# A change to a kernel

A Trainium2 kernel in Tile. Each change is traced through the code before it is run; then its result is given, and at the end why.

## The inputs

From the reference program:

~~~python
kernel_name = 'mk_conv_preact_d4_conv_nchw32_28bf94'
~~~

The reference program's inputs, by name, type and shape:

~~~text
x: float32 [16, 32, 128, 128]
L0_conv_A_a: float32 [128, 128]
L0_conv_A_m: float32 [128, 128]
L0_conv_beta: float32 [3]
L0_conv_W_add: float32 [128, 128]
L0_conv_W_mod: float32 [128, 128]
L0_conv_W1: float32 [128, 256]
L0_conv_b1: float32 [128]
L0_conv_w2: float32 [128]
L0_conv_b2: float32 [1]
L1_conv_offset_conv_w: float32 [18, 32, 3, 3]
L1_conv_offset_conv_b: float32 [18]
L1_conv_gn_offset_w: float32 [18]
L1_conv_gn_offset_b: float32 [18]
L1_conv_in_proj_w: float32 [36, 9]
L1_conv_conv1d_w: float32 [18, 4]
L1_conv_conv1d_b: float32 [18]
L1_conv_x_proj_w: float32 [33, 18]
L1_conv_dt_proj_w: float32 [18, 1]
L1_conv_dt_proj_b: float32 [18]
L1_conv_A_log: float32 [18, 16]
L1_conv_A_b_log: float32 [18, 16]
L1_conv_D_ssm: float32 [18]
L1_conv_out_proj_w: float32 [9, 18]
L1_conv_altho: float32 []
L1_conv_dsc_w: float32 [32, 32, 9, 1]
L1_conv_dsc_b: float32 [32]
L1_conv_gn_w: float32 [32]
L1_conv_gn_b: float32 [32]
L2_conv_weight: float32 [32, 32, 3, 3]
L2_conv_bias: float32 [32]
L3_conv_conv1_w: float32 [32, 160, 3, 3]
L3_conv_conv1_b: float32 [32]
L3_conv_conv2_w: float32 [32, 32, 3, 3]
L3_conv_conv2_b: float32 [32]
L3_conv_conv3_w: float32 [32, 32, 3, 3]
L3_conv_conv3_b: float32 [32]
L3_conv_conv4_w: float32 [32, 32, 3, 3]
L3_conv_conv4_b: float32 [32]
L3_conv_conv5_w: float32 [32, 32, 3, 3]
L3_conv_conv5_b: float32 [32]
L3_conv_conv6_w: float32 [32, 32, 3, 3]
L3_conv_conv6_b: float32 [32]
L3_conv_conv7_w: float32 [32, 32, 3, 3]
L3_conv_conv7_b: float32 [32]
L3_conv_deconv1_w: float32 [32, 32, 2, 2]
L3_conv_deconv1_b: float32 [32]
L3_conv_deconv2_w: float32 [32, 32, 2, 2]
L3_conv_deconv2_b: float32 [32]
L3_conv_deconv3_w: float32 [32, 32, 2, 2]
L3_conv_deconv3_b: float32 [32]
~~~

## The kernel

This version passes the check below. Parts that the changes do not touch are left out, as marked.

~~~python
import math
from contextlib import ExitStack
import numpy as np
import concourse.bass as bass
import concourse.tile as tile
from concourse import mybir
from concourse._compat import with_exitstack
F32 = mybir.dt.float32
AF = mybir.ActivationFunctionType
ALU = mybir.AluOpType
AX = mybir.AxisListType
PSUM = bass.MemoryType.PSUM
DRAM = bass.MemoryType.DRAM
P = 128
B, T, HW = 16, 32, 128
L = HW * HW
NG = B // 4
EPS = 1e-5
K9 = 9
DI = 18
NS = 16
CH = 512
def load(nc, pool, ap, tag):
    t = pool.tile(list(ap.shape), F32, name=tag, tag=tag)
    nc.sync.dma_start(t, ap)
    return t
def rstd_of(nc, pool, var, n, m, tag):
    r = pool.tile([n, m], F32, name=tag, tag=tag)
    nc.vector.tensor_scalar_add(r, var, EPS)
    nc.scalar.activation(r, r, AF.Sqrt)
    nc.vector.reciprocal(r, r)
    return r
def group_stats(nc, pool, psum, mv, avg, n, tag):
    pm = psum.tile([n, 2], F32, name=tag + "_pm", tag="gst")
    nc.tensor.matmul(pm[:, 0:1], avg, mv[:, 0:1], start=True, stop=True)
    mean = pool.tile([n, 1], F32, name=tag + "_m", tag="gs_m")
    nc.vector.tensor_copy(mean, pm[:, 0:1])
    d = pool.tile([n, 1], F32, name=tag + "_d", tag="gs_d")
    nc.vector.tensor_sub(d, mv[:, 0:1], mean)
    nc.vector.tensor_mul(d, d, d)
    nc.vector.tensor_add(d, d, mv[:, 1:2])
    pv = psum.tile([n, 2], F32, name=tag + "_pv", tag="gst")
    nc.tensor.matmul(pv[:, 0:1], avg, d, start=True, stop=True)
    return mean, pv[:, 0:1]
def pair_norm(nc, pool, psum, stats, pairavg, scale, bias, n, tag):
    mv = pool.tile([n, 2], F32, name=tag + "_mv", tag="pn_mv")
    nc.vector.bn_aggr(mv, stats)
    mean, var = group_stats(nc, pool, psum, mv, pairavg, n, tag)
    r = rstd_of(nc, pool, var, n, 1, "pn_r")
    nc.vector.tensor_copy(scale, r)
    nc.vector.tensor_scalar(bias, mean, r, -1.0, ALU.mult, ALU.mult)
def layer0(tc, w, x, x1, nb=B):
    nc = tc.nc
    with ExitStack() as ctx:
        cp = ctx.enter_context(tc.tile_pool(name="l0c", bufs=1))
        xp = ctx.enter_context(tc.tile_pool(name="l0x", bufs=2))
        wp = ctx.enter_context(tc.tile_pool(name="l0w", bufs=2))
        rp = ctx.enter_context(tc.tile_pool(name="l0r", bufs=3))
        sp = ctx.enter_context(tc.tile_pool(name="l0s", bufs=2))
        ps_s = ctx.enter_context(tc.tile_pool(name="l0ps", bufs=2, space=PSUM))
        ps_1 = ctx.enter_context(tc.tile_pool(name="l0p1", bufs=1, space=PSUM))
        xs = {}
        def fetch(b):
            xt = xp.tile([P, T, HW], F32, name="x", tag="x")
            for q in range(4):
                nc.sync.dma_start(
                    xt[:, 8 * q : 8 * q + 8],
                    x[b, 8 * q : 8 * q + 8].rearrange("t c d -> c t d"),
                )
            xs[b] = xt
# ... lines 71 to 81 left out
        zw = cp.tile([P, 63], F32, name="zw", tag="zw")
        nc.vector.memset(zw, 0.0)
        nc.sync.dma_start(zw[:, 31:32], w["w2"])
        nw2 = cp.tile([P, HW], F32, name="nw2", tag="nw2")
        nc.vector.tensor_scalar_mul(nw2, zw[:, 31:32].to_broadcast([P, HW]), -1.0)
        avg = cp.tile([P, P], F32, name="avg", tag="avg")
# ... lines 88 to 90 left out
        bm = cp.tile([P, 1], F32, name="bm", tag="bm")
# ... lines 92 to 100 left out
        def normalise(b):
            xt = xs[b]
            h = xp.tile([P, T, HW], F32, name="h", tag="h")
            sm = sp.tile([P, 16], F32, name="sm", tag="sm")
# ... lines 105 to 109 left out
            pm = ps_1.tile([P, 16], F32, name="pm", tag="tr")
            nc.tensor.matmul(pm, avg, sm, start=True, stop=True)
            nm = sp.tile([P, 16], F32, name="nm", tag="nm")
            nc.scalar.mul(nm, pm, -1.0)
            sq = sp.tile([P, 16], F32, name="sq", tag="sq")
# ... lines 115 to 119 left out
            pv = ps_1.tile([P, 16], F32, name="pv", tag="tr")
# ... lines 121 to 130 left out
        for b in range(nb):
# ... lines 132 to 135 left out
            for tt in range(T // 4):
                t0 = 4 * tt
                ptr = ps_1.tile([P, 4, HW], F32, name="ptr", tag="tr")
                for k in range(4):
                    nc.tensor.transpose(ptr[:, k], h[:, t0 + k], ident)
                hT = wp.tile([P, 4, HW], F32, name="hT", tag="hT")
                nc.scalar.copy(hT, ptr)
                hs = wp.tile([P, 4, HW], F32, name="hs", tag="hs")
# ... lines 144 to 149 left out
                pu = ps_s.tile([P, 4, HW], F32, name="pu", tag="pp")
                nc.tensor.matmul(pu, wu, hs, start=True, stop=True)
                pv = ps_s.tile([P, 4, HW], F32, name="pv", tag="pp")
                nc.tensor.matmul(pv, wv, hs, start=True, stop=True)
                su = wp.tile([P, 4, HW], F32, name="su", tag="su")
                nv = wp.tile([P, 4, HW], F32, name="nv", tag="nv")
# ... lines 156 to 159 left out
                pS = ps_s.tile([P, 4, HW], F32, name="pS", tag="pS")
                for i in range(32):
                    R = rp.tile([P, 4, 4, HW], F32, name="R", tag="R")
# ... lines 163 to 168 left out
                    for q in range(4):
                        nc.tensor.matmul(
                            pS[32 * q : 32 * q + 32], zw[:, 31 - i : 63 - i], R[:, q],
                            start=(i == 0), stop=False,
                            tile_position=(0, 32 * q), skip_group_check=True,
                        )
                for k in range(4):
# ... lines 176 to 178 left out
                G = wp.tile([P, 4, HW], F32, name="G", tag="G")
                nc.scalar.activation(G, pS, AF.Sigmoid, bias=b2)
                nc.vector.tensor_mul(G, G, aa.unsqueeze(1).to_broadcast([P, 4, HW]))
                pa = ps_1.tile([P, 4, HW], F32, name="pa", tag="pam")
                pm = ps_1.tile([P, 4, HW], F32, name="pmm", tag="pz")
                for k in range(4):
                    nc.tensor.matmul(pm[:, k], h[:, t0 + k], am, start=True, stop=True)
                mT = wp.tile([P, 4, HW], F32, name="mT", tag="mT")
# ... lines 187 to 189 left out
                aT = wp.tile([P, 4, HW], F32, name="aT", tag="aT")
                nc.scalar.copy(aT, pa)
                pz = ps_1.tile([P, 4, HW], F32, name="pz", tag="pz")
# ... lines 193 to 195 left out
                o = wp.tile([P, 4, HW], F32, name="o", tag="o")
                nc.vector.scalar_tensor_tensor(
                    o, h[:, t0 : t0 + 4], bet[:, 0:1], xt[:, t0 : t0 + 4], ALU.mult, ALU.add
                )
                nc.vector.tensor_add(o, o, pz)
                r0 = (b % 4) * T + t0
                nc.gpsimd.dma_start(
                    x1[b // 4][r0 : r0 + 4].rearrange("t (c d) -> c t d", d=HW), o
                )
                if tt == 3 and b + 1 < nb:
                    normalise(b + 1)
def clear_border(nc, t, n, m):
    nc.gpsimd.memset(t[:, 0], 0.0)
    nc.gpsimd.memset(t[:, n - 1], 0.0)
    nc.gpsimd.memset(t[:, 1 : n - 1, 0:1], 0.0)
    nc.gpsimd.memset(t[:, 1 : n - 1, m - 1 : m], 0.0)
def load_norm_padded(nc, pool, sp, psum, xg, pairavg, scale, bias, tag):
    hp = pool.tile([P, HW + 2, HW + 2], F32, name=tag, tag=tag)
    clear_border(nc, hp, HW + 2, HW + 2)
    for q in range(8):
        nc.sync.dma_start(
            hp[:, 1 + 16 * q : 17 + 16 * q, 1 : HW + 1],
            xg[:, 2048 * q : 2048 * q + 2048].rearrange("p (r c) -> p r c", c=HW),
        )
    st = sp.tile([P, 32, 6], F32, name=tag + "_st", tag="st32")
    for i in range(32):
        nc.vector.bn_stats(st[:, i], hp[:, 1 + 4 * i : 5 + 4 * i, 1 : HW + 1])
    pair_norm(nc, sp, psum, st, pairavg, scale, bias, P, tag)
    for q in range(4):
        v = hp[:, 1 + 32 * q : 33 + 32 * q, 1 : HW + 1]
        nc.vector.tensor_scalar(v, v, scale, bias, ALU.mult, ALU.add)
    return hp
def conv9(nc, ps, wt, src, r0, nr, nw):
    for t in range(9):
        dy, dx = divmod(t, 3)
        nc.tensor.matmul(
            ps, wt[:, t], src[:, r0 + dy : r0 + dy + nr, dx : dx + nw],
            start=(t == 0), stop=(t == 8),
        )
def layer1_offsets(tc, w, x1, tok, sb1, groups=range(NG)):
    nc = tc.nc
    with ExitStack() as ctx:
        cp = ctx.enter_context(tc.tile_pool(name="ac", bufs=1))
        hpool = ctx.enter_context(tc.tile_pool(name="ah", bufs=2))
        op = ctx.enter_context(tc.tile_pool(name="ao", bufs=1))
        sp = ctx.enter_context(tc.tile_pool(name="as", bufs=2))
        psum = ctx.enter_context(tc.tile_pool(name="ap", bufs=4, space=PSUM))
        psg = ctx.enter_context(tc.tile_pool(name="apg", bufs=2, space=PSUM))
        pairavg = load(nc, cp, w["pairavg"], "pairavg")
        wt = load(nc, cp, w["off_w"], "off_w")
        cols = load(nc, cp, w["off_cols"], "off_cols")
        for g in groups:
            hp = load_norm_padded(
                nc, hpool, sp, psg, x1[g], pairavg, sb1[:, g, 0:1], sb1[:, g, 1:2], "hp"
            )
            off = op.tile([40, L], F32, name="off", tag="off")
            st = sp.tile([40, 32, 6], F32, name="ost", tag="ost")
            for i in range(32):
                ps = psum.tile([40, 512], F32, name="ps", tag="ps")
                conv9(nc, ps, wt, hp, 4 * i, 4, HW)
                nc.scalar.activation(
                    off[:, 512 * i : 512 * i + 512].rearrange("p (h c r) -> p h r c", h=2, r=2),
                    ps.rearrange("p (h r c) -> p h r c", h=2, r=2),
                    AF.Identity, bias=cols[:, 0:1],
                )
                nc.vector.bn_stats(st[:, i], off[:, 512 * i : 512 * i + 512])
            sc = sp.tile([40, 1], F32, name="osc", tag="osc")
            bi = sp.tile([40, 1], F32, name="obi", tag="obi")
            pair_norm(nc, sp, psg, st, pairavg[:40, :40], sc, bi, 40, "on")
            nc.vector.tensor_mul(sc, sc, cols[:, 1:2])
            nc.vector.tensor_scalar(bi, bi, cols[:, 1:2], cols[:, 2:3], ALU.mult, ALU.add)
            for q in range(4):
                v = off[:, 4096 * q : 4096 * q + 4096]
                nc.scalar.activation(v, v, AF.Tanh, bias=bi, scale=sc)
            for b in range(4):
                r = ((4 * g + b) % 8) * K9
                nc.gpsimd.dma_start(tok[(4 * g + b) // 8][r : r + K9], off[10 * b : 10 * b + K9])
def layer1_scan(tc, w, tok, ymap, halves=(0, 1)):
    nc = tc.nc
    NR = 8 * K9
    NCH = L // CH
    with ExitStack() as ctx:
        cp = ctx.enter_context(tc.tile_pool(name="bc", bufs=1))
        wconv = load(nc, cp, w["m_in"], "m_in")
        cw = load(nc, cp, w["m_conv"], "m_conv")
        wc = cp.tile([NR, 2, 4, NR], F32, name="wc", tag="wc")
        for dh in range(2):
            nc.vector.tensor_mul(
                wc[:, dh], cw[:, dh], wconv[:, dh].unsqueeze(1).to_broadcast([NR, 4, NR])
            )
        wdt = load(nc, cp, w["m_x0"], "m_x0")
# ... lines 287 to 289 left out
        wbc = load(nc, cp, w["m_bc"], "m_bc")
        cols = load(nc, cp, w["m_cols"], "m_cols")
        wo = load(nc, cp, w["m_out"], "m_out")
        red = load(nc, cp, w["red"], "red")
# ... lines 294 to 299 left out
        a2 = cp.tile([NR, 1], F32, name="a2", tag="a2")
        nc.scalar.activation(a2, al, AF.Abs)
        nc.scalar.activation(a2, a2, AF.Exp, scale=-1.0)
        nc.vector.tensor_scalar_add(a2, a2, 1.0)
        nc.scalar.activation(a2, a2, AF.Ln)
        nc.vector.scalar_tensor_tensor(a2, al, 0.0, a2, ALU.max, ALU.add)
        nc.vector.tensor_scalar_max(a2, a2, 0.01)
        nc.vector.tensor_scalar_mul(wo, wo, a2)
        yp = ctx.enter_context(tc.tile_pool(name="by", bufs=1))
        for hb in halves:
            yacc = yp.tile([NR, L], F32, name="yacc", tag="yacc")
            with ExitStack() as c2:
                hd = c2.enter_context(tc.tile_pool(name="bh", bufs=2))
                sp = c2.enter_context(tc.tile_pool(name="bs", bufs=3))
                sst = c2.enter_context(tc.tile_pool(name="bst", bufs=2))
                dp = c2.enter_context(tc.tile_pool(name="bd", bufs=3, space=DRAM))
                ps2 = c2.enter_context(tc.tile_pool(name="bp", bufs=3, space=PSUM))
                def head(dr, c):
                    l0 = c * CH
                    yt = hd.tile([NR, CH + 6], F32, name="yt", tag="yt")
# ... lines 320 to 327 left out
                    for dh in range(2):
                        ps = ps2.tile([NR, CH], F32, name="psu", tag="mm")
# ... lines 330 to 334 left out
                        t = hd.tile([NR, CH], F32, name=f"u{dh}", tag=f"u{dh}")
                        nc.scalar.activation(t, ps, AF.Silu, bias=cols[:, dh, 0:1])
                        u.append(t)
                    for dh in range(2):
                        ps = ps2.tile([NR, CH], F32, name="psz", tag="mm")
# ... lines 340 to 342 left out
                        t = hd.tile([NR, CH], F32, name=f"z{dh}", tag=f"z{dh}")
# ... lines 344 to 346 left out
                    for i in range(2):
                        ps = ps2.tile([P, CH], F32, name="psbc", tag="mm")
# ... lines 349 to 352 left out
                        t = hd.tile([P, CH], F32, name=f"bc{i}", tag=f"bc{i}")
                        nc.scalar.copy(t, ps)
                        bc.append(t)
                    for dh in range(2):
                        ps = ps2.tile([NR, CH], F32, name="psdt", tag="mm")
# ... lines 358 to 361 left out
                        e = hd.tile([NR, CH], F32, name="e", tag="e")
                        nc.scalar.activation(e, ps, AF.Abs, bias=cols[:, dh, 1:2])
                        nc.scalar.activation(e, e, AF.Exp, scale=-1.0)
                        r = hd.tile([NR, CH], F32, name="r", tag="r")
# ... lines 366 to 369 left out
                        t = hd.tile([NR, 2, CH], F32, name=f"dt{dh}", tag=f"dt{dh}")
# ... lines 371 to 375 left out
                        m = dp.tile([NR, 2, CH], F32, name=f"dm{dh}", tag=f"dm{dh}")
# ... lines 377 to 379 left out
                for dr in range(2):
                    order = list(range(NCH)) if dr == 0 else list(range(NCH - 1, -1, -1))
                    state = sst.tile([P, DI], F32, name="state", tag="state")
                    nc.vector.memset(state, 0.0)
                    nxt = head(dr, order[0])
                    for n, c in enumerate(order):
                        yt, u, zs, dt, bc = nxt
                        gs = []
                        for dh in range(2):
                            py = ps2.tile([NR, CH], F32, name="py", tag="py")
                            for d9 in range(9):
                                d = 9 * dh + d9
                                dd = sp.tile([P, 2, CH], F32, name="dd", tag="dd", bufs=4)
# ... lines 393 to 395 left out
                                dA = sp.tile([P, CH], F32, name="dA", tag="dA")
# ... lines 397 to 399 left out
                                dB = sp.tile([P, CH], F32, name="dB", tag="dB")
                                nc.vector.tensor_mul(dB, bc[0], dd[:, 1])
                                hh = sp.tile([P, CH], F32, name="hh", tag="hh")
# ... lines 403 to 414 left out
                                hc = sp.tile([P, CH], F32, name="hc", tag="hc")
# ... lines 416 to 421 left out
                            t = hd.tile([NR, CH], F32, name=f"g{dh}", tag=f"g{dh}")
# ... lines 423 to 427 left out
                        po = ps2.tile([NR, CH], F32, name="po", tag="mm")
# ... lines 429 to 440 left out
            with tc.tile_pool(name="byt", bufs=1) as tp:
                yo = tp.tile([NR, HW, HW], F32, name="yo", tag="yo")
# ... lines 443 to 450 left out
def layer1_sample(tc, w, x1, x2, ymap, sb1, batches=range(B)):
    nc = tc.nc
    XB = 8
    HC = 4
    with ExitStack() as ctx:
        cp = ctx.enter_context(tc.tile_pool(name="cc", bufs=1))
        hpool = ctx.enter_context(tc.tile_pool(name="ch", bufs=1))
        fp = ctx.enter_context(tc.tile_pool(name="cf", bufs=4))
        yp = ctx.enter_context(tc.tile_pool(name="cy", bufs=3))
        op = ctx.enter_context(tc.tile_pool(name="co", bufs=1))
        xp = ctx.enter_context(tc.tile_pool(name="cx", bufs=1))
        sp = ctx.enter_context(tc.tile_pool(name="cs", bufs=2))
        psf = ctx.enter_context(tc.tile_pool(name="cpf", bufs=2, space=PSUM))
        pso = ctx.enter_context(tc.tile_pool(name="cpo", bufs=2, space=PSUM))
        psg = ctx.enter_context(tc.tile_pool(name="cpg", bufs=2, space=PSUM))
        dw = load(nc, cp, w["dsc_w"], "dsc_w")
        rows = load(nc, cp, w["dsc_rows"], "dsc_rows")
        ident = load(nc, cp, w["ident"], "ident")
        nrow = load(nc, cp, w["nrow"], "nrow")
        avg = cp.tile([P, P], F32, name="avg", tag="avg")
        nc.vector.memset(avg, 1.0 / P)
        h1, hg = None, None
        for b in batches:
            g, j = divmod(b, 4)
            if g != hg:
                h1, hg = hpool.tile([P, HW, HW], F32, name="h1", tag="h1"), g
# ... lines 477 to 485 left out
            xt = xp.tile([P, T, HW], F32, name="xt", tag="xt")
# ... lines 487 to 489 left out
            ob = op.tile([P, T, HW], F32, name="ob", tag="ob")
            feats = {}
            def features(n):
                ft = fp.tile([P, XB, K9 * T], F32, name="ft", tag="ft")
                for i in range(XB):
                    ps = psf.tile([P, K9 * T], F32, name="psf", tag="psf")
                    nc.tensor.matmul(
                        ps, h1[32 * j : 32 * j + 32, :, n * XB + i], dw[32 * j : 32 * j + 32],
                        start=True, stop=True,
                    )
                    nc.vector.tensor_scalar_mul(ft[:, i], ps, -1.0)
                feats[n] = ft
            po = None
            for n in range(HW // HC):
# ... lines 504 to 507 left out
                yb = yp.tile([P, K9, HC * HW], F32, name="yb", tag="yb")
# ... lines 509 to 514 left out
                if n % 4 == 0:
                    po = pso.tile([P, 4, HW], F32, name="po", tag="po")
# ... lines 517 to 525 left out
                if n % 4 == 3:
                    oc = yp.tile([P, 4, HW], F32, name="oc", tag="oc")
                    nc.scalar.copy(oc, po)
                    pt = pso.tile([P, 4, HC, T], F32, name="pt", tag="pt")
                    for m in range(4):
                        nc.tensor.transpose(
                            pt[:, m].rearrange("p c o -> p (c o)"), oc[:, m], ident
                        )
                    s = slice(c0 + HC - 16, c0 + HC)
                    nc.vector.tensor_add(
                        ob[:, :, s].rearrange("p o (m c) -> p o m c", c=HC),
                        pt.rearrange("p m c o -> p o m c"),
                        rows[:, 0].unsqueeze(2).unsqueeze(3).to_broadcast([P, T, 4, HC]),
                    )
            st = sp.tile([P, 8, 6], F32, name="st", tag="st")
            mv = sp.tile([P, 8, 2], F32, name="mv", tag="mv")
            for og in range(8):
                nc.vector.bn_stats(st[:, og], ob[:, 4 * og : 4 * og + 4])
                nc.vector.bn_aggr(mv[:, og], st[:, og])
            pm = psg.tile([P, 8], F32, name="pm", tag="pg")
            nc.tensor.matmul(pm, avg, mv[:, :, 0], start=True, stop=True)
            mean = sp.tile([P, 8], F32, name="mean", tag="mean")
            nc.vector.tensor_copy(mean, pm)
            d = sp.tile([P, 8], F32, name="d", tag="d")
# ... lines 550 to 552 left out
            pv = psg.tile([P, 8], F32, name="pv", tag="pg")
            nc.tensor.matmul(pv, avg, d, start=True, stop=True)
            r = rstd_of(nc, sp, pv, P, 8, "r8")
            sc = sp.tile([P, 8, 4], F32, name="sc", tag="sc")
            nc.vector.tensor_mul(
                sc, rows[:, 1].rearrange("p (a b) -> p a b", b=4),
                r.unsqueeze(2).to_broadcast([P, 8, 4]),
            )
            bi = sp.tile([P, 8, 4], F32, name="bi", tag="bi")
            nc.vector.tensor_mul(bi, sc, mean.unsqueeze(2).to_broadcast([P, 8, 4]))
            nc.vector.tensor_sub(bi, rows[:, 2].rearrange("p (a b) -> p a b", b=4), bi)
            scf = sc.rearrange("p a b -> p (a b)").unsqueeze(2).to_broadcast([P, T, HW])
            bif = bi.rearrange("p a b -> p (a b)").unsqueeze(2).to_broadcast([P, T, HW])
            nc.vector.tensor_add(xt, xt, bif)
            nc.vector.tensor_mul(ob, ob, scf)
            nc.vector.tensor_add(ob, ob, xt)
            nc.gpsimd.dma_start(
                x2[g][T * j : T * j + T].rearrange("o (r c) -> r o c", c=HW), ob
            )
def layer2(tc, w, x2, x3, sb3, groups=range(NG)):
    nc = tc.nc
    with ExitStack() as ctx:
        cp = ctx.enter_context(tc.tile_pool(name="dc", bufs=1))
        hpool = ctx.enter_context(tc.tile_pool(name="dh", bufs=2))
        xp = ctx.enter_context(tc.tile_pool(name="dx", bufs=2))
        sp = ctx.enter_context(tc.tile_pool(name="dsp", bufs=2))
        psum = ctx.enter_context(tc.tile_pool(name="dp", bufs=4, space=PSUM))
        psg = ctx.enter_context(tc.tile_pool(name="dpg", bufs=2, space=PSUM))
        pairavg = load(nc, cp, w["pairavg"], "pairavg")
        wt = load(nc, cp, w["l2_w"], "l2_w")
        bcol = load(nc, cp, w["l2_b"], "l2_b")
        for g in groups:
            sc = sp.tile([P, 1], F32, name="sc", tag="sc")
            bi = sp.tile([P, 1], F32, name="bi", tag="bi")
            hp = load_norm_padded(nc, hpool, sp, psg, x2[g], pairavg, sc, bi, "hp")
            st = sp.tile([P, 32, 6], F32, name="st3", tag="st3")
            for q in range(8):
                xs = xp.tile([P, 2048], F32, name="xs", tag="xs")
                nc.sync.dma_start(xs, x2[g][:, 2048 * q : 2048 * q + 2048])
                xo = xp.tile([P, 2048], F32, name="xo", tag="xo")
                for i in range(4):
                    ps = psum.tile([P, 512], F32, name="ps", tag="ps")
                    conv9(nc, ps, wt, hp, 16 * q + 4 * i, 4, HW)
                    v = slice(512 * i, 512 * i + 512)
                    nc.vector.scalar_tensor_tensor(
                        xo[:, v], ps, bcol, xs[:, v], ALU.add, ALU.add
                    )
                    nc.vector.bn_stats(st[:, 4 * q + i], xo[:, v])
                nc.scalar.dma_start(x3[g][:, 2048 * q : 2048 * q + 2048], xo)
            pair_norm(nc, sp, psg, st, pairavg, sb3[:, g, 0:1], sb3[:, g, 1:2], P, "n3")
def layer3_edges(tc, w, x3, p1, sb3, batches=range(B)):
    nc = tc.nc
    with ExitStack() as ctx:
        cp = ctx.enter_context(tc.tile_pool(name="ec", bufs=1))
        ap = ctx.enter_context(tc.tile_pool(name="ea", bufs=2))
        fp = ctx.enter_context(tc.tile_pool(name="ef", bufs=1))
        op = ctx.enter_context(tc.tile_pool(name="eo", bufs=2))
        sp = ctx.enter_context(tc.tile_pool(name="es", bufs=2))
        psum = ctx.enter_context(tc.tile_pool(name="ep", bufs=4, space=PSUM))
        psg = ctx.enter_context(tc.tile_pool(name="epg", bufs=2, space=PSUM))
        wt = load(nc, cp, w["c1_w"], "c1_w")
        bcol = load(nc, cp, w["c1_b"], "c1_b")
        selq = load(nc, cp, w["selq"], "selq")
        avg = cp.tile([P, P], F32, name="avg", tag="avg")
        nc.vector.memset(avg, 1.0 / P)
        cb = cp.tile([P, NG, 4, 2], F32, name="cb", tag="cb")
        for q in range(4):
            pq = psg.tile([P, NG, 2], F32, name="pq", tag="pg")
            nc.tensor.matmul(pq, selq[:, q], sb3, start=True, stop=True)
            nc.vector.tensor_copy(cb[:, :, q], pq)
        W1 = HW + 2
        for b in batches:
            g, j = divmod(b, 4)
            a = ap.tile([P, 36, W1], F32, name="a", tag="a")
            xg = x3[g][T * j : T * j + T].rearrange("c (r w) -> c r w", w=HW)
            nc.gpsimd.memset(a[0:32, 0:2, 1 : HW + 1], 0.0)
            nc.gpsimd.memset(a[96:128, 34:36, 1 : HW + 1], 0.0)
            for q in range(4):
                lo, hi = max(0, 32 * q - 2), min(HW, 32 * q + 34)
                o = lo - (32 * q - 2)
                nc.sync.dma_start(
                    a[32 * q : 32 * q + 32, o : o + hi - lo, 1 : HW + 1], xg[:, lo:hi]
                )
            v = a[:, :, 1 : HW + 1]
            nc.vector.tensor_scalar(v, v, cb[:, g, j, 0:1], cb[:, g, j, 1:2], ALU.mult, ALU.add)
            nc.scalar.copy(a[0:32, 1, 1 : HW + 1], a[0:32, 3, 1 : HW + 1])
            nc.scalar.copy(a[96:128, 34, 1 : HW + 1], a[96:128, 32, 1 : HW + 1])
            nc.scalar.copy(a[:, :, 0:1], a[:, :, 2:3])
            nc.scalar.copy(a[:, :, HW + 1 : HW + 2], a[:, :, HW - 1 : HW])
            def s(dy, dx):
                return a[:, 1 + dy : 35 + dy, 1 + dx : 1 + dx + HW]
            f = []
            for i in range(5):
                t = fp.tile([P, 34, W1], F32, name=f"f{i}", tag=f"f{i}")
# ... lines 647 to 650 left out
            V = nc.vector
# ... lines 652 to 667 left out
            mv = sp.tile([P, 5, 2], F32, name="mv", tag="mv")
            for i in range(5):
                st = sp.tile([P, 8, 6], F32, name="st", tag="st")
# ... lines 671 to 673 left out
            pm = psg.tile([P, 5], F32, name="pm", tag="pg")
            nc.tensor.matmul(pm, avg, mv[:, :, 0], start=True, stop=True)
            mean = sp.tile([P, 5], F32, name="mean", tag="mean")
            V.tensor_copy(mean, pm)
            d = sp.tile([P, 5], F32, name="d", tag="d")
# ... lines 679 to 681 left out
            pv = psg.tile([P, 5], F32, name="pv", tag="pg")
            nc.tensor.matmul(pv, avg, d, start=True, stop=True)
            r = sp.tile([P, 5], F32, name="r", tag="r")
# ... lines 685 to 694 left out
            pl = op.tile([P, 16, 64], F32, name="pl", tag="pl")
            for n in range(8):
                ps = psum.tile([P, 4, HW], F32, name="ps", tag="ps")
# ... lines 698 to 713 left out
def layer3_net(tc, w, x3, p1, out, sb3, groups=range(NG)):
    nc = tc.nc
    with ExitStack() as ctx:
        cp = ctx.enter_context(tc.tile_pool(name="fc", bufs=1))
        ap = ctx.enter_context(tc.tile_pool(name="fa", bufs=1))
        bp = ctx.enter_context(tc.tile_pool(name="fb", bufs=1))
        xp = ctx.enter_context(tc.tile_pool(name="fx", bufs=2))
        psum = ctx.enter_context(tc.tile_pool(name="fp", bufs=6, space=PSUM))
# ... lines 722 to 724 left out
        def conv_pool(i, src, n, dst):
            nr = 512 // n
            for q in range(n // nr):
                ps = psum.tile([P, nr, n], F32, name="ps", tag="ps")
                conv9(nc, ps, wc[i], src, nr * q, nr, n)
                m = bp.tile([P, nr // 2, n // 2], F32, name="m", tag="m", bufs=3)
# ... lines 731 to 738 left out
        def conv(i, src, n, dst):
            nr = min(n, 512 // n)
            for q in range(n // nr):
                ps = psum.tile([P, nr, n], F32, name="ps", tag="ps")
                conv9(nc, ps, wc[i], src, nr * q, nr, n)
                nc.scalar.activation(
                    dst[:, nr * q : nr * q + nr], ps, AF.Identity, bias=bb[:, i - 2 : i - 1]
                )
        def deconv(i, src, n, dst):
            nr = min(n, 512 // n)
            for q in range(n // nr):
                for pq in range(4):
                    a, c = divmod(pq, 2)
                    ps = psum.tile([P, nr, n], F32, name="ps", tag="ps")
# ... lines 753 to 761 left out
        def padded(pool, n, tag, bufs=1):
            t = pool.tile([P, n + 2, n + 2], F32, name=tag, tag=tag, bufs=bufs)
            clear_border(nc, t, n + 2, n + 2)
            return t
        for g in groups:
# ... lines 767 to 772 left out
            d1 = bp.tile([P, 16, 16], F32, name="d1", tag="d1")
# ... lines 774 to 776 left out
            d2 = bp.tile([P, 32, 32], F32, name="d2", tag="d2")
# ... lines 778 to 780 left out
            d3 = bp.tile([P, 64, 64], F32, name="d3", tag="d3")
# ... lines 782 to 784 left out
            for q in range(16):
                xs = xp.tile([P, 1024], F32, name="xs", tag="xs")
                nc.sync.dma_start(xs, x3[g][:, 1024 * q : 1024 * q + 1024])
                xn = xp.tile([P, 1024], F32, name="xn", tag="xn")
# ... lines 789 to 791 left out
                for i in range(2):
                    ps = psum.tile([P, 512], F32, name="ps", tag="ps")
# ... lines 794 to 806 left out
def network(ctx, tc, w, x, out):
    nc = tc.nc
    dram = ctx.enter_context(tc.tile_pool(name="scratch", bufs=1, space=DRAM))
    def scratch(shape, tag):
        return dram.tile(shape, F32, name=tag, tag=tag)
    x1 = [scratch([P, L], f"x1_{g}") for g in range(NG)]
    x2 = [scratch([P, L], f"x2_{g}") for g in range(NG)]
    x3 = [scratch([P, L], f"x3_{g}") for g in range(NG)]
    tok = [scratch([8 * K9, L], f"tok_{h}") for h in range(2)]
    ymap = [scratch([8 * K9, HW, HW], f"ymap_{h}") for h in range(2)]
    p1 = [scratch([P, 64, 64], f"p1_{g}") for g in range(NG)]
    keep = ctx.enter_context(tc.tile_pool(name="keep", bufs=1))
    sb1 = keep.tile([P, NG, 2], F32, name="sb1", tag="sb1")
    sb3 = keep.tile([P, NG, 2], F32, name="sb3", tag="sb3")
    layer0(tc, w, x, x1)
    layer1_offsets(tc, w, x1, tok, sb1)
    layer1_scan(tc, w, tok, ymap)
    layer1_sample(tc, w, x1, x2, ymap, sb1)
    layer2(tc, w, x2, x3, sb3)
    layer3_edges(tc, w, x3, p1, sb3)
    layer3_net(tc, w, x3, p1, out, sb3)
def _diag(a, n):
    i, o = a.shape[0], a.shape[-1]
    r = np.zeros((n * i,) + a.shape[1:-1] + (n * o,), a.dtype)
    for k in range(n):
        r[k * i : (k + 1) * i, ..., k * o : (k + 1) * o] = a
    return r
def _col(a, n):
    return np.tile(a, n)[:, None]
def pack(inp):
    f = np.float32
    w = {}
    i = {k.split("_", 2)[2]: v for k, v in inp.items() if k.startswith("L0_")}
    w["ident"] = np.eye(P, dtype=f)
    w["wu"] = i["W1"][:, :P].T
    w["wv"] = i["W1"][:, P:].T
    w["b1"] = i["b1"][:, None]
    w["b2"] = _col(i["b2"], P)
    w["w2"] = i["w2"][:, None]
    w["aa"] = i["A_a"].T
    w["am"] = i["A_m"].T
    w["wadd"] = i["W_add"].T
    w["wmod"] = i["W_mod"].T
    w["beta"] = np.tile(i["beta"], (P, 1))
    i = {k.split("_", 2)[2]: v for k, v in inp.items() if k.startswith("L1_")}
    w["pairavg"] = np.kron(np.eye(P // 2, dtype=f), np.full((2, 2), 0.5, f))
    ow = i["offset_conv_w"][:10].reshape(10, T, 9).transpose(1, 2, 0)
    w["off_w"] = _diag(ow, 4)
    w["off_cols"] = np.concatenate(
        [_col(i[k][:10], 4) for k in ("offset_conv_b", "gn_offset_w", "gn_offset_b")], 1
    )
    iw = i["in_proj_w"].reshape(4, 9, K9).transpose(2, 0, 1)
    w["m_in"] = _diag(iw, 8)
    cw = i["conv1d_w"].reshape(2, 9, 4).transpose(0, 2, 1)
    w["m_conv"] = np.tile(np.tile(cw, (1, 1, 8))[None], (72, 1, 1, 1))
    xw = i["x_proj_w"]
    x0 = np.broadcast_to(xw[0].reshape(2, 9).T[:, :, None, None], (9, 2, 2, 9))
    w["m_x0"] = _diag(x0, 8)
    w["m_dtw"] = np.tile(np.tile(i["dt_proj_w"].reshape(2, 9), (1, 8))[None], (72, 1, 1))
    bc = xw[1:].reshape(2, NS, 2, 9).transpose(3, 2, 0, 1)
    w["m_bc"] = _diag(bc, 8)
    w["m_cols"] = np.stack(
        [np.tile(i[k].reshape(2, 9), (1, 8)).T for k in ("conv1d_b", "dt_proj_b", "D_ssm")], 2
    )
    w["m_out"] = _diag(i["out_proj_w"].reshape(K9, 2, 9).transpose(2, 1, 0), 8)
    w["m_a"] = np.tile(np.stack([i["A_log"].T, i["A_b_log"].T], 1), (8, 1, 1))
    w["altho"] = np.tile(np.reshape(i["altho"], (1, 1)), (72, 1))
    red = np.zeros((NS, 9, 9), f)
    for d in range(9):
        red[:, d, d] = 1.0
    w["red"] = _diag(red, 8)
    cum = np.zeros((K9, K9), f)
    for k in range(K9):
        for m in range(min(k, 5), max(k, 3) + 1):
            if k != 4:
                cum[m, k] = 1.0
    w["cum"] = _diag(cum, 8)
    pat = 2 * np.arange(2)[:, None, None] + np.arange(2)[None, None, :] + np.zeros((1, HW, 1))
    w["rowpat"] = np.tile(pat.reshape(1, CH).astype(f), (72, 1))
    w["dsc_w"] = np.tile(i["dsc_w"][..., 0].transpose(1, 2, 0).reshape(T, K9 * T), (4, 1))
    w["dsc_rows"] = np.tile(np.stack([i["dsc_b"], i["gn_w"], i["gn_b"]])[None], (P, 1, 1))
    w["nrow"] = -np.arange(P, dtype=f)[:, None]
    def conv(a):
        return _diag(a.reshape(a.shape[0], a.shape[1], 9).transpose(1, 2, 0), 4)
    w["l2_w"] = conv(inp["L2_conv_weight"])
    w["l2_b"] = _col(inp["L2_conv_bias"], 4)
    i = {k.split("_", 2)[2]: v for k, v in inp.items() if k.startswith("L3_")}
    w["c1_w"] = np.stack([conv(i["conv1_w"][:, T * n : T * n + T]) for n in range(5)], 1)
    w["c1_b"] = _col(i["conv1_b"], 4)
    selq = np.zeros((4, T, 4, 4, T), f)
    for q in range(4):
        for c in range(T):
            selq[q, c, q, :, c] = 1.0
    w["selq"] = selq.reshape(P, 4, P)
    for n in range(2, 8):
        w[f"c{n}_w"] = conv(i[f"conv{n}_w"])
    for n in range(1, 4):
        w[f"d{n}_w"] = _diag(i[f"deconv{n}_w"].reshape(T, T, 4).transpose(0, 2, 1), 4)
    w["l3_b"] = np.concatenate(
        [_col(i[f"conv{n}_b"], 4) for n in range(2, 8)]
        + [_col(i[f"deconv{n}_b"], 4) for n in range(1, 4)], 1,
    )
    return {k: np.ascontiguousarray(v) for k, v in w.items()}
def kernel(**inputs):
    import concourse.bacc as bacc
    from concourse.bass_utils import run_bass_kernel_spmd
    inputs = {k: np.asarray(v) for k, v in inputs.items()}
    nc = bacc.Bacc("TRN2", target_bir_lowering=False, num_devices=1)
    arrays, aps = {}, {}
    for name, a in {"x": inputs["x"], **pack(inputs)}.items():
        arrays[f"in_{name}"] = np.ascontiguousarray(a)
        aps[name] = nc.dram_tensor(
            f"in_{name}", a.shape, mybir.dt.from_np(a.dtype), kind="ExternalInput"
        ).ap()
    out = nc.dram_tensor("out_0", (B, T, HW, HW), F32, kind="ExternalOutput").ap()
    with tile.TileContext(nc) as tc:
        network(tc, aps, aps["x"], out)
    r = run_bass_kernel_spmd(nc, [arrays], core_ids=[0])
    return r.results[0]["out_0"]
~~~

## The check

Each version is built for the chip and then run in the instruction-level simulator with its race detector on. The run must end, and the outputs must be finite and agree with the reference within bounds. A version can fail by a data race, a semaphore race, a deadlock, NaN or inf, wrong values, a read of memory that it has not written, or a refusal by the build. The simulator fills memory that was never written with NaN and refuses most reads of bytes that still belong to an earlier tile. Tile gives a tile its slot at its first write; tiles of one tag take their slots in the order in which the code first writes them, while other ready work may be reordered; a deadlock over slots is found when the kernel is built.

## Change 1, to the kernel above

~~~diff
--- before.py
+++ after.py
@@ -209,22 +209,6 @@
     nc.gpsimd.memset(t[:, n - 1], 0.0)
     nc.gpsimd.memset(t[:, 1 : n - 1, 0:1], 0.0)
     nc.gpsimd.memset(t[:, 1 : n - 1, m - 1 : m], 0.0)
-def load_norm_padded(nc, pool, sp, psum, xg, pairavg, scale, bias, tag):
-    hp = pool.tile([P, HW + 2, HW + 2], F32, name=tag, tag=tag)
-    clear_border(nc, hp, HW + 2, HW + 2)
-    for q in range(8):
-        nc.sync.dma_start(
-            hp[:, 1 + 16 * q : 17 + 16 * q, 1 : HW + 1],
-            xg[:, 2048 * q : 2048 * q + 2048].rearrange("p (r c) -> p r c", c=HW),
-        )
-    st = sp.tile([P, 32, 6], F32, name=tag + "_st", tag="st32")
-    for i in range(32):
-        nc.vector.bn_stats(st[:, i], hp[:, 1 + 4 * i : 5 + 4 * i, 1 : HW + 1])
-    pair_norm(nc, sp, psum, st, pairavg, scale, bias, P, tag)
-    for q in range(4):
-        v = hp[:, 1 + 32 * q : 33 + 32 * q, 1 : HW + 1]
-        nc.vector.tensor_scalar(v, v, scale, bias, ALU.mult, ALU.add)
-    return hp
 def conv9(nc, ps, wt, src, r0, nr, nw):
     for t in range(9):
         dy, dx = divmod(t, 3)
@@ -232,44 +216,87 @@
             ps, wt[:, t], src[:, r0 + dy : r0 + dy + nr, dx : dx + nw],
             start=(t == 0), stop=(t == 8),
         )
+def load_windows(nc, pool, xg, j, tag):
+    t = pool.tile([P, HW // 2, HW + 2], F32, name=tag, tag=tag)
+    n = HW // 2
+    nc.gpsimd.memset(t[:, :, 0:1], 0.0)
+    nc.gpsimd.memset(t[:, :, HW + 1 : HW + 2], 0.0)
+    rows = xg[T * j : T * j + T].rearrange("c (r w) -> c r w", w=HW)
+    for s in range(4):
+        lo, hi = (1, n) if s == 0 else (0, n - 1) if s == 3 else (0, n)
+        a = 2 * lo + s - 1
+        nc.sync.dma_start(
+            t[32 * s : 32 * s + 32, lo:hi, 1 : HW + 1], rows[:, a : a + 2 * (hi - lo) - 1 : 2]
+        )
+    return t
+def norm_windows(nc, sp, psum, t, avg, tag):
+    n = HW // 2
+    st = sp.tile([P, 16, 6], F32, name=tag + "_st", tag="st16")
+    for i in range(16):
+        nc.vector.bn_stats(st[:, i], t[:, 4 * i : 4 * i + 4, 1 : HW + 1])
+    sb = sp.tile([P, 2], F32, name=tag + "_sb", tag="nw_sb")
+    pair_norm(nc, sp, psum, st, avg, sb[:, 0:1], sb[:, 1:2], P, tag)
+    for q in range(2):
+        v = t[:, 32 * q : 32 * q + 32, 1 : HW + 1]
+        nc.vector.tensor_scalar(v, v, sb[:, 0:1], sb[:, 1:2], ALU.mult, ALU.add)
+    nc.gpsimd.memset(t[0:32, 0, :], 0.0)
+    nc.gpsimd.memset(t[96:128, n - 1, :], 0.0)
+    return sb
 def layer1_offsets(tc, w, x1, tok, sb1, groups=range(NG)):
     nc = tc.nc
+    NO = 3 * 32 + 10
     with ExitStack() as ctx:
         cp = ctx.enter_context(tc.tile_pool(name="ac", bufs=1))
-        hpool = ctx.enter_context(tc.tile_pool(name="ah", bufs=2))
+        hpool = ctx.enter_context(tc.tile_pool(name="ah", bufs=4))
         op = ctx.enter_context(tc.tile_pool(name="ao", bufs=1))
         sp = ctx.enter_context(tc.tile_pool(name="as", bufs=2))
         psum = ctx.enter_context(tc.tile_pool(name="ap", bufs=4, space=PSUM))
         psg = ctx.enter_context(tc.tile_pool(name="apg", bufs=2, space=PSUM))
-        pairavg = load(nc, cp, w["pairavg"], "pairavg")
-        wt = load(nc, cp, w["off_w"], "off_w")
+        avgw = load(nc, cp, w["avgw"], "avgw")
+        avgo = load(nc, cp, w["avgo"], "avgo")
+        selw = load(nc, cp, w["selw"], "selw")
+        wt = load(nc, cp, w["off_ww"], "off_ww")
         cols = load(nc, cp, w["off_cols"], "off_cols")
         for g in groups:
-            hp = load_norm_padded(
-                nc, hpool, sp, psg, x1[g], pairavg, sb1[:, g, 0:1], sb1[:, g, 1:2], "hp"
-            )
-            off = op.tile([40, L], F32, name="off", tag="off")
-            st = sp.tile([40, 32, 6], F32, name="ost", tag="ost")
-            for i in range(32):
-                ps = psum.tile([40, 512], F32, name="ps", tag="ps")
-                conv9(nc, ps, wt, hp, 4 * i, 4, HW)
-                nc.scalar.activation(
-                    off[:, 512 * i : 512 * i + 512].rearrange("p (h c r) -> p h r c", h=2, r=2),
-                    ps.rearrange("p (h r c) -> p h r c", h=2, r=2),
-                    AF.Identity, bias=cols[:, 0:1],
-                )
-                nc.vector.bn_stats(st[:, i], off[:, 512 * i : 512 * i + 512])
-            sc = sp.tile([40, 1], F32, name="osc", tag="osc")
-            bi = sp.tile([40, 1], F32, name="obi", tag="obi")
-            pair_norm(nc, sp, psg, st, pairavg[:40, :40], sc, bi, 40, "on")
+            hw = []
+            pc = psg.tile([P, 2], F32, name="pc", tag="pc", bufs=1)
+            for j in range(4):
+                t = load_windows(nc, hpool, x1[g], j, "hw")
+                sb = norm_windows(nc, sp, psg, t, avgw, f"w{j}")
+                nc.tensor.matmul(pc, selw[:, j], sb, start=(j == 0), stop=(j == 3))
+                hw.append(t)
+            nc.vector.tensor_copy(sb1[:, g], pc)
+            off = op.tile([P, L], F32, name="off", tag="off")
+            st = sp.tile([P, 32, 6], F32, name="ost", tag="ost")
+            nc.vector.memset(st, 0.0)
+            for i in range(16):
+                o = off[:, 1024 * i : 1024 * i + 1024]
+                ov = o.rearrange("p (h c r) -> p h c r", h=4, r=2)
+                for r in range(2):
+                    ps = psum.tile([P, 4, HW], F32, name="ps", tag="ps")
+                    for dx in range(3):
+                        for j in range(4):
+                            nc.tensor.matmul(
+                                ps[32 * j : 32 * j + 10], wt[:, r, dx],
+                                hw[j][:, 4 * i : 4 * i + 4, dx : dx + HW],
+                                start=(dx == 0), stop=(dx == 2), tile_position=(0, 32 * j),
+                            )
+                    nc.scalar.activation(
+                        ov[:NO, :, :, r], ps[:NO], AF.Identity, bias=cols[:NO, 0:1]
+                    )
+                for q in range(2):
+                    nc.vector.bn_stats(st[:NO, 2 * i + q], o[:NO, 512 * q : 512 * q + 512])
+            sc = sp.tile([P, 1], F32, name="osc", tag="osc")
+            bi = sp.tile([P, 1], F32, name="obi", tag="obi")
+            pair_norm(nc, sp, psg, st, avgo, sc, bi, P, "on")
             nc.vector.tensor_mul(sc, sc, cols[:, 1:2])
             nc.vector.tensor_scalar(bi, bi, cols[:, 1:2], cols[:, 2:3], ALU.mult, ALU.add)
             for q in range(4):
-                v = off[:, 4096 * q : 4096 * q + 4096]
-                nc.scalar.activation(v, v, AF.Tanh, bias=bi, scale=sc)
+                v = off[:NO, 4096 * q : 4096 * q + 4096]
+                nc.scalar.activation(v, v, AF.Tanh, bias=bi[:NO], scale=sc[:NO])
             for b in range(4):
                 r = ((4 * g + b) % 8) * K9
-                nc.gpsimd.dma_start(tok[(4 * g + b) // 8][r : r + K9], off[10 * b : 10 * b + K9])
+                nc.gpsimd.dma_start(tok[(4 * g + b) // 8][r : r + K9], off[32 * b : 32 * b + K9])
 def layer1_scan(tc, w, tok, ymap, halves=(0, 1)):
     nc = tc.nc
     NR = 8 * K9
@@ -573,33 +600,65 @@
     nc = tc.nc
     with ExitStack() as ctx:
         cp = ctx.enter_context(tc.tile_pool(name="dc", bufs=1))
-        hpool = ctx.enter_context(tc.tile_pool(name="dh", bufs=2))
+        hpool = ctx.enter_context(tc.tile_pool(name="dh", bufs=4))
         xp = ctx.enter_context(tc.tile_pool(name="dx", bufs=2))
         sp = ctx.enter_context(tc.tile_pool(name="dsp", bufs=2))
         psum = ctx.enter_context(tc.tile_pool(name="dp", bufs=4, space=PSUM))
         psg = ctx.enter_context(tc.tile_pool(name="dpg", bufs=2, space=PSUM))
-        pairavg = load(nc, cp, w["pairavg"], "pairavg")
-        wt = load(nc, cp, w["l2_w"], "l2_w")
+        avgw = load(nc, cp, w["avgw"], "avgw")
+        avg2 = load(nc, cp, w["avg2"], "avg2")
+        sel2 = load(nc, cp, w["sel2"], "sel2")
+        wt = load(nc, cp, w["l2_ww"], "l2_ww")
         bcol = load(nc, cp, w["l2_b"], "l2_b")
         for g in groups:
-            sc = sp.tile([P, 1], F32, name="sc", tag="sc")
-            bi = sp.tile([P, 1], F32, name="bi", tag="bi")
-            hp = load_norm_padded(nc, hpool, sp, psg, x2[g], pairavg, sc, bi, "hp")
-            st = sp.tile([P, 32, 6], F32, name="st3", tag="st3")
-            for q in range(8):
-                xs = xp.tile([P, 2048], F32, name="xs", tag="xs")
-                nc.sync.dma_start(xs, x2[g][:, 2048 * q : 2048 * q + 2048])
-                xo = xp.tile([P, 2048], F32, name="xo", tag="xo")
-                for i in range(4):
-                    ps = psum.tile([P, 512], F32, name="ps", tag="ps")
-                    conv9(nc, ps, wt, hp, 16 * q + 4 * i, 4, HW)
-                    v = slice(512 * i, 512 * i + 512)
-                    nc.vector.scalar_tensor_tensor(
-                        xo[:, v], ps, bcol, xs[:, v], ALU.add, ALU.add
-                    )
-                    nc.vector.bn_stats(st[:, 4 * q + i], xo[:, v])
-                nc.scalar.dma_start(x3[g][:, 2048 * q : 2048 * q + 2048], xo)
-            pair_norm(nc, sp, psg, st, pairavg, sb3[:, g, 0:1], sb3[:, g, 1:2], P, "n3")
+            pc = psg.tile([P, 2], F32, name="pc", tag="pc", bufs=1)
+            for pr in range(2):
+                hw = []
+                for j in range(2):
+                    t = load_windows(nc, hpool, x2[g], 2 * pr + j, "hw")
+                    norm_windows(nc, sp, psg, t, avgw, f"w{j}")
+                    hw.append(t)
+                xv = [
+                    a[64 * pr : 64 * pr + 64].rearrange("c (h r w) -> c r h w", r=2, w=HW)
+                    for a in (x2[g], x3[g])
+                ]
+                st = sp.tile([P, 16, 6], F32, name="st3", tag="st3")
+                for q in range(4):
+                    xs = xp.tile([P, 16, HW], F32, name="xs", tag="xs")
+                    for j in range(2):
+                        for r in range(2):
+                            p0 = 64 * j + 32 * r
+                            nc.sync.dma_start(
+                                xs[p0 : p0 + 32],
+                                xv[0][32 * j : 32 * j + 32, r, 16 * q : 16 * q + 16],
+                            )
+                    xo = xp.tile([P, 16, HW], F32, name="xo", tag="xo")
+                    for i in range(4):
+                        ps = psum.tile([P, 4, HW], F32, name="ps", tag="ps")
+                        r0 = 16 * q + 4 * i
+                        for dx in range(3):
+                            for j in range(2):
+                                nc.tensor.matmul(
+                                    ps[64 * j : 64 * j + 64], wt[:, dx],
+                                    hw[j][:, r0 : r0 + 4, dx : dx + HW],
+                                    start=(dx == 0), stop=(dx == 2), tile_position=(0, 64 * j),
+                                )
+                        v = xo[:, 4 * i : 4 * i + 4]
+                        nc.vector.scalar_tensor_tensor(
+                            v, ps, bcol, xs[:, 4 * i : 4 * i + 4], ALU.add, ALU.add
+                        )
+                        nc.vector.bn_stats(st[:, 4 * q + i], v)
+                    for j in range(2):
+                        for r in range(2):
+                            p0 = 64 * j + 32 * r
+                            nc.scalar.dma_start(
+                                xv[1][32 * j : 32 * j + 32, r, 16 * q : 16 * q + 16],
+                                xo[p0 : p0 + 32],
+                            )
+                sb = sp.tile([P, 2], F32, name="sb", tag="sb")
+                pair_norm(nc, sp, psg, st, avg2, sb[:, 0:1], sb[:, 1:2], P, "n3")
+                nc.tensor.matmul(pc, sel2[:, pr], sb, start=(pr == 0), stop=(pr == 1))
+            nc.vector.tensor_copy(sb3[:, g], pc)
 def layer3_edges(tc, w, x3, p1, sb3, batches=range(B)):
     nc = tc.nc
     with ExitStack() as ctx:
@@ -849,12 +908,6 @@
     w["wmod"] = i["W_mod"].T
     w["beta"] = np.tile(i["beta"], (P, 1))
     i = {k.split("_", 2)[2]: v for k, v in inp.items() if k.startswith("L1_")}
-    w["pairavg"] = np.kron(np.eye(P // 2, dtype=f), np.full((2, 2), 0.5, f))
-    ow = i["offset_conv_w"][:10].reshape(10, T, 9).transpose(1, 2, 0)
-    w["off_w"] = _diag(ow, 4)
-    w["off_cols"] = np.concatenate(
-        [_col(i[k][:10], 4) for k in ("offset_conv_b", "gn_offset_w", "gn_offset_b")], 1
-    )
     iw = i["in_proj_w"].reshape(4, 9, K9).transpose(2, 0, 1)
     w["m_in"] = _diag(iw, 8)
     cw = i["conv1d_w"].reshape(2, 9, 4).transpose(0, 2, 1)
@@ -888,7 +941,39 @@
     w["nrow"] = -np.arange(P, dtype=f)[:, None]
     def conv(a):
         return _diag(a.reshape(a.shape[0], a.shape[1], 9).transpose(1, 2, 0), 4)
-    w["l2_w"] = conv(inp["L2_conv_weight"])
+    eye2 = np.kron(np.eye(T // 2, dtype=f), np.ones((2, 2), f))
+    mid = np.zeros((4, T, 4, T), f)
+    mid[1:3] = (0.25 * eye2)[None, :, None, :]
+    w["avgw"] = mid.reshape(P, P)
+    selw = np.zeros((4, T, 4, 4, T), f)
+    for j in range(4):
+        selw[1, :, j, j] = np.eye(T, dtype=f)
+    w["selw"] = selw.reshape(P, 4, P)
+    avgo = np.zeros((4, 32, 4, 32), f)
+    for j in range(4):
+        avgo[j, :10, j, :10] = np.kron(np.eye(5, dtype=f), np.full((2, 2), 0.5, f))
+        avgo[j, 10:, j, 10:] = np.eye(22, dtype=f)
+    w["avgo"] = avgo.reshape(P, P)
+    avg2 = np.zeros((2, 2, T, 2, 2, T), f)
+    for j in range(2):
+        avg2[j, :, :, j] = (0.25 * eye2)[None, :, None, :]
+    w["avg2"] = avg2.reshape(P, P)
+    sel2 = np.zeros((2, 2, T, 2, 4, T), f)
+    for pr in range(2):
+        for j in range(2):
+            sel2[j, 0, :, pr, 2 * pr + j] = np.eye(T, dtype=f)
+    w["sel2"] = sel2.reshape(P, 2, P)
+    def window(a):
+        r = np.zeros((4, a.shape[1], 2, 3, a.shape[0]), f)
+        for row in range(2):
+            r[row : row + 3, :, row] = a.transpose(2, 1, 3, 0)
+        return r.reshape(4 * a.shape[1], 2, 3, a.shape[0])
+    w["off_ww"] = window(inp["L1_conv_offset_conv_w"][:10])
+    oc = np.zeros((4, 32, 3), f)
+    for n, k in enumerate(("offset_conv_b", "gn_offset_w", "gn_offset_b")):
+        oc[:, :10, n] = inp["L1_conv_" + k][:10]
+    w["off_cols"] = oc.reshape(P, 3)
+    w["l2_ww"] = window(inp["L2_conv_weight"]).transpose(0, 2, 1, 3).reshape(P, 3, 2 * T)
     w["l2_b"] = _col(inp["L2_conv_bias"], 4)
     i = {k.split("_", 2)[2]: v for k, v in inp.items() if k.startswith("L3_")}
     w["c1_w"] = np.stack([conv(i["conv1_w"][:, T * n : T * n + T]) for n in range(5)], 1)
~~~

### Trace

1. Hunks in diff order.
- `load_norm_padded` is removed, and with it tag `hp` and the `clear_border` call made before its loads.
- `load_windows` is added: tile `[P, 64, 130]`, tag `hw`, two column memsets, four DMAs of stepped rows.
- `norm_windows` is added: tags `st16` and `nw_sb`, 16 `bn_stats`, `pair_norm`, two normalising passes, then two row memsets.
- `layer1_offsets`: pool `ah` goes to bufs=4; weights become `avgw`, `avgo`, `selw`, `off_ww`; PSUM tag `pc` has bufs=1; `ps` is `[P, 4, HW]` with output at partitions `32*j : 32*j+10`; `off` is `[P, L]`; NO = 106.
- `layer2`: the same windows, output at `64*j`, `xs`/`xo` as `[P, 16, HW]`, `avg2`, `sel2`, `l2_ww`, `pc`.
- `pack`: the old arrays go; new arrays are built under the new names.

2. Row slices of `load_windows`. Partition block s at window m should hold image row 2m+s-1.
- s=0: lo=1, hi=64, a=1, slice 1:126:2, which is 63 rows (1..125) into m=1..63.
- s=1: a=0, slice 0:127:2, 64 rows. s=2: a=1, slice 1:128:2, 64 rows.
- s=3: hi=63, a=2, slice 2:127:2, 63 rows (2..126) into m=0..62.

Counts match the destinations and no row index leaves 0..127. The DMA side closes as in bounds.

3. Who writes the two missing windows? For s=0 the missing one is `t[0:32, 0, 1:129]` (row -1), and for s=3 it is `t[96:128, 63, 1:129]` (row 128). The memsets in `load_windows` are `t[:, :, 0:1]` and `t[:, :, HW + 1 : HW + 2]`, so only columns 0 and 129. The DMAs skip both rows by their `lo:hi`. After `load_windows` returns, 128 columns in each of those two blocks have no writer.

4. First reader, with g=0, j=0. `norm_windows` runs `bn_stats(st[:, 0], t[:, 0:4, 1 : HW + 1])`. It covers all 128 partitions, so it takes in partitions 0-31 at m=0, columns 1..128. At i=7 it reads m=28..31, all written. At i=15 it reads m=60..63, which takes in partitions 96-127 at m=63. The memsets `t[0:32, 0, :]` and `t[96:128, n - 1, :]` come after `pair_norm` and after both `tensor_scalar` passes. Could they run earlier? They follow those reads in program order on the same bytes, so dependency tracking keeps them behind. Nothing fills the bytes before the read. The first `tensor_scalar` (q=0) reads the m=0 hole again, and q=1 reads the m=63 hole.

5. What do the bytes hold? Pool `ah` follows the released pools of `layer0`, whose `l0x` alone takes 64 KiB per partition and which precede it in the same space. If the place was used, the bytes still belong to a tile of `layer0` and the read is refused. If it never was, they are NaN. Either way it is a read of memory the version has not written into this tile.

6. Does a zero weight save it? `avgw` fills only `mid[1:3]`, so rows of blocks 0 and 3 are zero. That shields finite garbage only: the contraction of `group_stats` multiplies `mv` of every partition, and 0 times NaN is NaN. The averaging hides the wrong statistic but not the read that produced it.

7. PSUM in `layer1_offsets`. For r=0, dx=0..2 and j=0..3, the matmuls write partitions 0-9, 32-41, 64-73 and 96-105 of `ps`. Then `nc.scalar.activation(ov[:NO, ...], ps[:NO], ...)` reads partitions 0..105. Who writes 10-31, 42-63 and 74-95? No printed line does. The Trainium skill's PSUM page says that inactive partitions of a written quadrant get their written bit set while the data is left untouched, so that bit supplies no value. This is a second read of unwritten data, on every one of the 32 `ps` tiles, but later than step 4.

8. Accumulation of `ps`. The flags are `start=(dx == 0)` per j, each j in its own quadrant. The PSUM page makes a first matmul clear bits only over the bank × quadrants it writes, so the four interleaved groups do not clear one another. In `layer2` each j covers two whole quadrants (0-63 and 64-127), all written. The flags are sound.

9. `pc` spans j=0..3 with other matmuls between. It has its own tag with bufs=1, and the `gst` tiles have theirs, so they are in different banks. `start=(j == 0)` opens it and `stop=(j == 3)` closes it; the copy into `sb1[:, g]` follows. Banks in `layer1_offsets`: 4 for `ps`, 2 for `gst`, 1 for `pc`, so 7 of 8. In `layer2` it is again 7.

10. SBUF in `layer1_offsets`, per partition: four `hw` slots of 64·130·4 = 33,280 B are 133,120; `off` is 65,536; sum 198,656. Constants are 512 + 512 + 2,048 + 240 + 12 = 3,324. `ost` twice is 1,536 and `st16` twice is 768. The seven small tags doubled, at a generous 128 B each, are 1,792, and `keep` is 64. The total is about 206,140 against about 212,800. It fits by this count. In `layer2`, 133,120 plus 32,768 for `xs` and `xo` is well clear.

11. Slots of `hw`. One group fills four slots. The next group's first write of slot 0 waits for the last conv matmul of the earlier group; those readers need only tiles already loaded. No cycle appears. In `layer2`, two pairs use the four slots.

12. Names: `avgw`, `avgo`, `selw`, `off_ww`, `off_cols`, `avg2`, `sel2` and `l2_ww` are all set in `pack`, and `pairavg`, `off_w` and `l2_w` have no remaining reader in the printed lines. `off_ww[4*32, 2, 3, 10]` gives `wt[:, r, dx]` as `[128, 10]`, which matches a 10-partition output. `ost` is memset to zero over all 128 partitions, so its unused rows are written before `bn_aggr`. That suspicion is closed; the hole of `ps` is not covered by it.

13. Weighing. The premature `bn_stats` of step 4 happens on every schedule, on the first window tile of the first group, before the PSUM hole of step 7 is met. NaN and wrong values would only be consequences of that read. The forecast is a failure by a read of memory that was not written, or that still holds an earlier tile's data.

Verdict before the run: it reads memory that it has not written, or goes out of bounds (chance of passing: 4 in 100).

### Result

The version read memory that it had not written, or went out of bounds.

~~~text
RuntimeError: Attempt to read data for sbuf tensor hw_33633 (id: 5243) accessed memory that's potentially conflicting with
  - wmod_124 (line 24, id: 17)
  - bet_126 (line 24, id: 18)
  - zw_128 (line 82, id: 19)
~~~

## Trying a fix

Steps 3 to 5 found it: hw_33633 is a window tile, its row hole still over layer0's wmod_124, bet_126 and zw_128. Step 7's hole in ps[:NO] is the same slip; step 12 left unused ost rows with a zero count for bn_aggr. All three are mended.

~~~diff
--- before.py
+++ after.py
@@ -222,4 +222,6 @@
     nc.gpsimd.memset(t[:, :, 0:1], 0.0)
     nc.gpsimd.memset(t[:, :, HW + 1 : HW + 2], 0.0)
+    nc.gpsimd.memset(t[0:32, 0, 1 : HW + 1], 0.0)
+    nc.gpsimd.memset(t[96:128, n - 1, 1 : HW + 1], 0.0)
     rows = xg[T * j : T * j + T].rearrange("c (r w) -> c r w", w=HW)
     for s in range(4):
@@ -240,10 +242,10 @@
         v = t[:, 32 * q : 32 * q + 32, 1 : HW + 1]
         nc.vector.tensor_scalar(v, v, sb[:, 0:1], sb[:, 1:2], ALU.mult, ALU.add)
-    nc.gpsimd.memset(t[0:32, 0, :], 0.0)
-    nc.gpsimd.memset(t[96:128, n - 1, :], 0.0)
+    nc.gpsimd.memset(t[0:32, 0, 1 : HW + 1], 0.0)
+    nc.gpsimd.memset(t[96:128, n - 1, 1 : HW + 1], 0.0)
     return sb
 def layer1_offsets(tc, w, x1, tok, sb1, groups=range(NG)):
     nc = tc.nc
-    NO = 3 * 32 + 10
+    NO = 4 * 32
     with ExitStack() as ctx:
         cp = ctx.enter_context(tc.tile_pool(name="ac", bufs=1))
@@ -278,5 +280,5 @@
                         for j in range(4):
                             nc.tensor.matmul(
-                                ps[32 * j : 32 * j + 10], wt[:, r, dx],
+                                ps[32 * j : 32 * j + 32], wt[:, r, dx],
                                 hw[j][:, 4 * i : 4 * i + 4, dx : dx + HW],
                                 start=(dx == 0), stop=(dx == 2), tile_position=(0, 32 * j),
@@ -969,5 +971,7 @@
             r[row : row + 3, :, row] = a.transpose(2, 1, 3, 0)
         return r.reshape(4 * a.shape[1], 2, 3, a.shape[0])
-    w["off_ww"] = window(inp["L1_conv_offset_conv_w"][:10])
+    w["off_ww"] = window(
+        np.pad(inp["L1_conv_offset_conv_w"][:10], ((0, 22), (0, 0), (0, 0), (0, 0)))
+    )
     oc = np.zeros((4, 32, 3), f)
     for n, k in enumerate(("offset_conv_b", "gn_offset_w", "gn_offset_b")):
~~~

Both row holes are zero before bn_stats and zeroed again after the bias; avgw ignores their blocks. Off_ww padded to 32 outputs fills every partition of ps, and NO = 128 gives every ost row real counts. Off_ww grows from 240 to 768 bytes per partition, so step 10's total becomes about 206,670 of about 212,800. Some risk stays in the SBUF packing and in the interleaved PSUM groups. Chance of passing: 80 in 100.

The patched version passed the check.

The run confirms the patch as a whole; the patched version was not run on a chip. The message bears out only the `hw` hole. The padding of `off_ww` and NO = 128 were not tested alone, so no run shows a failure from the `ps` hole or harm from zero-count `ost` rows. The windows are kept; the activation, `bn_stats` and Tanh now cover 22 further partitions. Narrowing the late memsets was not shown to be needed.

## Why change 1 failed

The rule is the stated check's: most reads of bytes that still belong to an earlier tile are refused, and a later write or a zero weight does not excuse this read. The message names the tile, not the instruction; the first `bn_stats` is the likely reader. Before the change, `load_norm_padded` called `clear_border` first, and its loads filled the whole interior that the statistics read.

On a chip (not run), finite leftovers would be multiplied by zero and then overwritten; NaN or inf leftovers would spoil the averages. What every hole holds is not settled.

The trace in hindsight. The forecast was right. Step 4 decided it, and the result settles the either/or of step 5: bytes of earlier tiles were there.

Step 11 is false in "waits for the last conv matmul of the earlier group": slot 0 holds the j=0 tile, whose last reader is the j=0 matmul at i=15, r=1, dx=2, while the group's last is j=3. The conclusion of no cycle stands. The 32 `ps` tiles of step 7 are those of one group; the four groups have 128. The other numbers recount, 206,140 B included.

The hole of step 7 stands in the code, but no run reached it alone. The patched version closes it, since each j then writes all 32 partitions of its quadrant.

To carry over. For most reads, every byte of a tile that an instruction reads needs a write to that tile ordered before the read, even if a zero weight discards the value later. When loads skip part of a tile, or a clearing moves later, find the first reader of that part and the write before it.
